# Vector-engine ordering of the edge-aggregation bookkeeping (marking equal sources, computing scatter indices) around the message pipeline in the mixed phase

A Trainium2 kernel in raw Bass, reviewed for correctness before it was run.

## The reference

~~~python
import numpy as np
import jax
import jax.numpy as jnp
def _softmax(x, axis=-1):
    return jax.nn.softmax(x, axis=axis)
def _gelu(x):
    return jax.nn.gelu(x, approximate=True)
def _silu(x):
    return jax.nn.silu(x)
def _sigmoid(x):
    return jax.nn.sigmoid(x)
def _layernorm(x, axis=-1, eps=1e-05):
    m = jnp.mean(x, axis=axis, keepdims=True)
    v = jnp.var(x, axis=axis, keepdims=True)
    return (x - m) / jnp.sqrt(v + eps)
def _scatter_add(tgt, idx, src, axis=0):
    return tgt.at[idx].add(src)
def _segment_sum(src, seg, n):
    return jax.ops.segment_sum(src, seg, n)
kernel_name = 'mk_gnn_resnorm_d1_gnn_r64_8cc6f9'
def setup_inputs(seed: int=0):
    np.random.seed(seed)
    _w = jnp.asarray
    def _rec_inputs():
        import jax
        import jax.numpy as jnp
        _gk = jax.random.key(seed)
        x = -0.000202 + 1 * jax.random.normal(jax.random.fold_in(_gk, 1), (100000, 128), jnp.float32)
        src = jax.random.randint(jax.random.fold_in(_gk, 2), (50000,), 0, 100000, jnp.int32)
        dst = jnp.minimum((100000 * jax.random.uniform(jax.random.fold_in(_gk, 3), (50000,)) ** 2.0).astype(jnp.int32), 99999)
        _o = jnp.argsort(dst, stable=True)
        src = src[_o]
        dst = dst[_o]
        edge_attr_20 = -8.62073e-06 + 0.999901 * jax.random.normal(jax.random.fold_in(_gk, 12), (50000, 20), jnp.float32)
        edge_weight = jax.random.uniform(jax.random.fold_in(_gk, 13), (50000,), jnp.float32, 0.0, 0.999999)
        return (x, src, dst, edge_attr_20, edge_weight)
    x, src, dst, edge_attr_20, edge_weight = _rec_inputs()
    def _L0_gnn_setup():
        import jax, jax.numpy as jnp
        import numpy as np
        N_ATOMS = 50000
        N_EDGES = 25000
        N_ATOM_BASIS = 128
        N_RBF = 20
        N_FILTERS = 128
        LOG2 = 0.6931471805599453
        def ssp(x):
            return jax.nn.softplus(x) - LOG2
        key = jax.random.key(seed)
        ks = jax.random.split(key, 16)
        x = jax.random.normal(ks[0], (N_ATOMS, N_ATOM_BASIS), dtype=jnp.float32)
        f_ij = jax.random.normal(ks[1], (N_EDGES, N_RBF), dtype=jnp.float32)
        rcut_ij = jax.random.uniform(ks[2], (N_EDGES,), dtype=jnp.float32)
        idx_i = jnp.sort(jax.random.randint(ks[3], (N_EDGES,), 0, N_ATOMS))
        idx_j = jax.random.randint(ks[4], (N_EDGES,), 0, N_ATOMS)
        s = lambda fi: 1.0 / np.sqrt(fi)
        W_in2f = jax.random.normal(ks[5], (N_ATOM_BASIS, N_FILTERS), dtype=jnp.float32) * s(N_ATOM_BASIS)
        W_f1 = jax.random.normal(ks[6], (N_RBF, N_FILTERS), dtype=jnp.float32) * s(N_RBF)
        b_f1 = jnp.zeros((N_FILTERS,), dtype=jnp.float32)
        W_f2 = jax.random.normal(ks[7], (N_FILTERS, N_FILTERS), dtype=jnp.float32) * s(N_FILTERS)
        b_f2 = jnp.zeros((N_FILTERS,), dtype=jnp.float32)
        W_o1 = jax.random.normal(ks[8], (N_FILTERS, N_ATOM_BASIS), dtype=jnp.float32) * s(N_FILTERS)
        b_o1 = jnp.zeros((N_ATOM_BASIS,), dtype=jnp.float32)
        W_o2 = jax.random.normal(ks[9], (N_ATOM_BASIS, N_ATOM_BASIS), dtype=jnp.float32) * s(N_ATOM_BASIS)
        b_o2 = jnp.zeros((N_ATOM_BASIS,), dtype=jnp.float32)
        return {'x': x, 'f_ij': f_ij, 'rcut_ij': rcut_ij, 'idx_i': idx_i, 'idx_j': idx_j, 'W_in2f': W_in2f, 'W_f1': W_f1, 'b_f1': b_f1, 'W_f2': W_f2, 'b_f2': b_f2, 'W_o1': W_o1, 'b_o1': b_o1, 'W_o2': W_o2, 'b_o2': b_o2}
    _L0_gnn_all = _L0_gnn_setup()
    _L0_gnn_in = {k: v for k, v in _L0_gnn_all.items() if k in ('W_in2f', 'W_f1', 'b_f1', 'W_f2', 'b_f2', 'W_o1', 'b_o1', 'W_o2', 'b_o2')}
    del _L0_gnn_all
    return {'x': x, 'src': src, 'dst': dst, 'edge_attr_20': edge_attr_20, 'edge_weight': edge_weight, 'L0_gnn_W_in2f': _L0_gnn_in['W_in2f'], 'L0_gnn_W_f1': _L0_gnn_in['W_f1'], 'L0_gnn_b_f1': _L0_gnn_in['b_f1'], 'L0_gnn_W_f2': _L0_gnn_in['W_f2'], 'L0_gnn_b_f2': _L0_gnn_in['b_f2'], 'L0_gnn_W_o1': _L0_gnn_in['W_o1'], 'L0_gnn_b_o1': _L0_gnn_in['b_o1'], 'L0_gnn_W_o2': _L0_gnn_in['W_o2'], 'L0_gnn_b_o2': _L0_gnn_in['b_o2']}
def reference(x, src, dst, edge_attr_20, edge_weight, L0_gnn_W_in2f, L0_gnn_W_f1, L0_gnn_b_f1, L0_gnn_W_f2, L0_gnn_b_f2, L0_gnn_W_o1, L0_gnn_b_o1, L0_gnn_W_o2, L0_gnn_b_o2):
    import jax
    import jax.numpy as jnp
    def _L0_gnn_ref(x, f_ij, rcut_ij, idx_i, idx_j, W_in2f, W_f1, b_f1, W_f2, b_f2, W_o1, b_o1, W_o2, b_o2):
        import jax, jax.numpy as jnp
        import numpy as np
        N_ATOMS = 50000
        N_EDGES = 25000
        N_ATOM_BASIS = 128
        N_RBF = 20
        N_FILTERS = 128
        LOG2 = 0.6931471805599453
        def ssp(x):
            return jax.nn.softplus(x) - LOG2
        h = x @ W_in2f
        Wij = ssp(f_ij @ W_f1 + b_f1) @ W_f2 + b_f2
        Wij = Wij * rcut_ij[:, None]
        x_ij = h[idx_j] * Wij
        agg = jax.ops.segment_sum(x_ij, idx_i, num_segments=h.shape[0])
        out = ssp(agg @ W_o1 + b_o1) @ W_o2 + b_o2
        return out
    x = _layernorm(x + _L0_gnn_ref(x, edge_attr_20, edge_weight, src, dst, L0_gnn_W_in2f, L0_gnn_W_f1, L0_gnn_b_f1, L0_gnn_W_f2, L0_gnn_b_f2, L0_gnn_W_o1, L0_gnn_b_o1, L0_gnn_W_o2, L0_gnn_b_o2), axis=-1)
    return x
_drawn_inputs = setup_inputs
def setup_inputs(seed=0):
    import zlib
    import numpy as np
    out = dict(_drawn_inputs(seed))
    spreads = {'L0_gnn_b_f1': (0.0, 0.727),
     'L0_gnn_b_f2': (0.0, 0.336),
     'L0_gnn_b_o1': (0.0, 0.1),
     'L0_gnn_b_o2': (0.0, 0.1)}
    factors = {}
    for name, (base, spread) in spreads.items():
        noise = np.random.default_rng([zlib.crc32(name.encode()), seed]).standard_normal(out[name].shape)
        drawn = base * np.exp(spread * noise) if base else spread * noise
        out[name] = jnp.asarray(drawn.astype(out[name].dtype))
    for name, factor in factors.items():
        out[name] = (out[name] * factor).astype(out[name].dtype)
    return out
~~~

## The kernel before

This version passed the check below.

~~~python
import concourse.bass as bass
from concourse import mybir
from contextlib import ExitStack
def gnn_resnorm_kernel(nc, x, dstT, src, srcT, attrT, weightT, W_in2f, W_f1, b_f1, W_f2, b_f2,
                       W_o1, b_o1, W_o2, b_o2, out):
    f32, bf16, i32 = mybir.dt.float32, mybir.dt.bfloat16, mybir.dt.int32
    ALU = mybir.AluOpType
    ACT = mybir.ActivationFunctionType
    N, F = x.shape
    R, E = attrT.shape
    TE, NTILES = dstT.shape
    T = 4
    GE = T * TE
    NG = E // GE
    U = 4
    V = 8
    V0 = 2
    VS = 4
    NI = NG // U
    LEAD = 12
    NM = NI - LEAD
    assert NI * U == NG and NG * GE == E and NTILES * TE == E and F == 128
    MIX = tuple((j, (2 * j, 2 * j + 1)) for j in range(U))
    LAST_BACKS = NG + V0 - V * (NM - 1)
    RING = (LEAD + 1) * U
    assert V == 2 * U and V % VS == 0 and V0 % 2 == 0 and V0 == len(MIX[0][1]) and 0 < LAST_BACKS <= V
    DUMP = GE
    CN = 12
    Q = CN // 4
    NCH = N // (128 * CN)
    NPP = NCH * CN
    ND = 128 * NPP
    TP, TN = 80, 2
    assert ND + TP * TN == N
    NS = 4
    KN = NCH // NS
    assert Q * NS % 6 == 0
    assert NCH == KN * NS + 1
    LOG2 = 0.6931471805599453
    EPS = 1e-5
    assert N + DUMP < (1 << 24)
    agg_dram = nc.dram_tensor("agg_dram", [N + DUMP, F], f32, kind="Internal").ap()
    ZN = 12
    NZ = (N + DUMP) // (128 * ZN)
    ZREST = N + DUMP - NZ * 128 * ZN
    assert ZREST % ZN == 0 and ZREST // ZN <= 128
    def chunked(a):
        return a[0:ND, :].rearrange("(p c) f -> p (c f)", c=NPP)
    def rest(a):
        return a[ND:N, :].rearrange("(p c) f -> p (c f)", c=TN)
    x_ch, agg_ch, out_ch = chunked(x), chunked(agg_dram), chunked(out)
    def wait(engine, semaphore, count):
        if not isinstance(count, int) or count > 0:
            engine.wait_ge(semaphore, count)
    def after(i, j):
        return (i, j + 1) if j + 1 < U else (i + 1, 0)
    def before(i, j):
        return (i, j - 1) if j > 0 else (i - 1, U - 1)
    ctx = ExitStack()
    with ctx:
        def sb(name, shape, dt=f32):
            return ctx.enter_context(nc.sbuf_tensor(name, shape, dt))
        def sem(name):
            return ctx.enter_context(nc.semaphore(name))
        w_in = sb("w_in", [F, F])
        w_f1 = sb("w_f1", [R, F])
        w_f2 = sb("w_f2", [F, F])
        w_o1 = sb("w_o1", [F, F])
        w_o2 = sb("w_o2", [F, F])
        bf1_col = sb("bf1_col", [F, 1])
        bo1_col = sb("bo1_col", [F, 1])
        bf2_col = sb("bf2_col", [F, 1])
        bo2_row = sb("bo2_row", [1, F])
        cf_col = sb("cf_col", [F, 1])
        c_row = sb("c_row", [1, F])
        c_parts = sb("c_parts", [1, 3, F], bf16)
        c3 = sb("c3", [3, T, F], bf16)
        ones3 = sb("ones3", [3, 128], bf16)
        neg_bf1, neg_bo1 = sb("neg_bf1", [F, 1]), sb("neg_bo1", [F, 1])
        left_f1, left_o1 = sb("left_f1", [F, 1]), sb("left_o1", [F, 1])
        ident = sb("ident", [128, 128])
        zeros = sb("zeros", [128, ZN * F])
        weight = sb("weight", [TE, NTILES])
        src_col = sb("src_col", [TE, NTILES], i32)
        src_f = sb("src_f", [TE, NTILES])
        dump_i = sb("dump_i", [TE, T], i32)
        dump = sb("dump", [TE, T])
        not_after = sb("not_after", [TE, GE])
        dst_all = sb("dst_all", [TE, NTILES], i32)
        dst_idx = [sb(f"dst_idx{j}", [TE, T], i32) for j in range(U)]
        attr = [sb(f"attr{j}", [R, GE]) for j in range(U)]
        xg = [sb(f"xg{j}", [TE, T, F]) for j in range(U)]
        e1 = sb("e1", [F, GE])
        s1 = [sb(f"s1_{k}", [F, GE]) for k in range(2)]
        xt = [sb(f"xt{k}", [F, GE]) for k in range(2)]
        h = sb("h", [F, GE])
        mt = [sb(f"mt{k}", [F, GE]) for k in range(2)]
        msg = sb("msg", [128, RING * T * F])
        src_row = [sb(f"src_row{v}", [128, GE], i32) for v in range(VS)]
        SAME_AT = [TE * t * (t + 1) // 2 for t in range(T + 1)]
        same = [sb(f"same{k}", [TE, SAME_AT[T]]) for k in range(2)]
        rank = [sb(f"rank{k}", [TE, T]) for k in range(2)]
        dumped = sb("dumped", [TE, T])
        agg_idx = [sb(f"agg_idx{v}", [TE, T], i32) for v in range(VS)]
        sums = [sb(f"sums{v}", [TE, T, F]) for v in range(VS)]
        xn, an, rows_out = ([msg[:, n * CN * F:(n + 1) * CN * F].rearrange("p (c f) -> p c f", c=CN)
                         for n in range(a, a + NS)] for a in (0, NS, 2 * NS))
        s2 = [sb(f"s2_{k}", [F, 512]) for k in range(2)]
        e2 = [sb(f"e2_{k}", [F, 512]) for k in range(3)]
        stats = sb("stats", [128, CN, 6])
        dmean = sb("dmean", [128, CN])
        msum = [sb(f"msum{k}", [128, CN]) for k in range(2)]
        m2 = sb("m2", [128, CN])
        var = [sb(f"var{k}", [128, CN]) for k in range(2)]
        rstd0 = [sb(f"rstd0_{k}", [128, CN]) for k in range(2)]
        newton = sb("newton", [128, CN])
        rstd = [sb(f"rstd{k}", [128, CN]) for k in range(2)]
        nmean = [sb(f"nmean{k}", [128, CN]) for k in range(2)]
        bank = [ctx.enter_context(nc.psum_tensor(f"bank{n}", [128, 512], f32)) for n in range(8)]
        z1_ps, xt_ps, h_ps, w_ps, m_ps, sum_ps = bank[0:6]
        c_ps = bank[7]
        z2_ps, y_ps = bank[0:3], bank[3:5]
        weights_in = sem("weights_in")
        edges_in = sem("edges_in")
        c3_in = sem("c3_in")
        dst_in = sem("dst_in")
        src_in = [sem(f"src_in{v}") for v in range(VS)]
        attr_in = [sem(f"attr_in{j}") for j in range(U)]
        xg_in = [sem(f"xg_in{j}") for j in range(U)]
        zeroed = sem("zeroed")
        added = sem("added")
        xn_in = [sem(f"xn_in{s}") for s in range(NS)]
        an_in = [sem(f"an_in{s}") for s in range(NS)]
        out_done = [sem(f"out_done{s}") for s in range(NS)]
        zeros_set = sem("zeros_set")
        pool_consts = sem("pool_consts")
        dve_consts = sem("dve_consts")
        left_ready = sem("left_ready")
        split_step = sem("split_step")
        c_parts_ready = sem("c_parts_ready")
        idx_ready = sem("idx_ready")
        gather_turns = sem("gather_turns")
        add_turns = sem("add_turns")
        z1_ready = sem("z1_ready")
        abs1_ready = sem("abs1_ready")
        e1_ready = sem("e1_ready")
        l1_ready = sem("l1_ready")
        s1_ready = sem("s1_ready")
        xtp_ready = sem("xtp_ready")
        xt_ready = sem("xt_ready")
        hp_ready = sem("hp_ready")
        h_ready = sem("h_ready")
        w_ready = sem("w_ready")
        mt_ready = sem("mt_ready")
        mp_ready = sem("mp_ready")
        msg_ready = sem("msg_ready")
        same_ready = sem("same_ready")
        dumped_ready = sem("dumped_ready")
        agg_idx_ready = sem("agg_idx_ready")
        sump_ready = sem("sump_ready")
        sums_ready = sem("sums_ready")
        z2_ready = sem("z2_ready")
        abs2_ready = sem("abs2_ready")
        e2_ready = sem("e2_ready")
        l2_ready = sem("l2_ready")
        s2_ready = sem("s2_ready")
        y_ready = sem("y_ready")
        xy_ready = sem("xy_ready")
        stats_ready = sem("stats_ready")
        moments_ready = sem("moments_ready")
        square_ready = sem("square_ready")
        newton_turns = sem("newton_turns")
        newton_1_ready = sem("newton_1_ready")
        newton_2_ready = sem("newton_2_ready")
        var_ready = sem("var_ready")
        lnvar_ready = sem("lnvar_ready")
        rough_ready = sem("rough_ready")
        newton_3_ready = sem("newton_3_ready")
        norm_ready = sem("norm_ready")
        rows_ready = sem("rows_ready")
        normalise_turns = sem("normalise_turns")
        N_WEIGHTS = 9
        def batch(k, s, q, back):
            n = Q * s + q - back
            turns = n // (Q * NS)
            n -= turns * Q * NS
            return NS * (k + turns) + n // Q, n // Q, n % Q, Q * NS * (k + turns) + n
        def b_slot(s, q):
            return (Q * s + q) % 2
        def z_slot(s, q):
            return (Q * s + q) % 3
        def real(*at_batch):
            return not isinstance(at_batch[3], int) or at_batch[3] >= 0
        def node_loop(engine, step):
            for s in range(NS):
                for q in range(Q):
                    step(0, s, q)
            with engine.Fori(1, KN) as k:
                for s in range(NS):
                    for q in range(Q):
                        step(k, s, q)
            for q in range(Q):
                step(KN, 0, q)
        LAST = (KN, 0, Q - 1)
        REST = Q * NCH
        RS, RB = 1, REST % 2
        block = ctx.enter_context(nc.Block())
        @block.sync
        def _(sp):
            sp.dma_start(dst_all[:, :], dstT).then_inc(dst_in, 16)
            for j in range(U):
                sp.dma_start(attr[j][:, :], attrT[:, j * GE:(j + 1) * GE]).then_inc(attr_in[j], 16)
            for t, a in ((w_f1, W_f1), (w_in, W_in2f), (w_f2, W_f2), (w_o1, W_o1), (w_o2, W_o2)):
                sp.dma_start(t[:, :], a).then_inc(weights_in, 16)
            sp.dma_start(bf1_col[:, :], b_f1.rearrange("(p a) -> p a", a=1)).then_inc(weights_in, 16)
            sp.dma_start(bo1_col[:, :], b_o1.rearrange("(p a) -> p a", a=1)).then_inc(weights_in, 16)
            sp.dma_start(bf2_col[:, :], b_f2.rearrange("(p a) -> p a", a=1)).then_inc(weights_in, 16)
            sp.dma_start(bo2_row[:, :], b_o2.rearrange("(a n) -> a n", a=1)).then_inc(weights_in, 16)
            sp.dma_start(weight[:, :], weightT).then_inc(edges_in, 16)
            sp.dma_start(src_col[:, :], srcT).then_inc(edges_in, 16)
            for v in range(VS):
                slot = (v + V0) % VS
                sp.dma_start(src_row[slot][:, :], src[v * GE:(v + 1) * GE].partition_broadcast(128)).then_inc(src_in[slot], 16)
            def next_front(i, j):
                sp.wait_ge(z1_ready, U * i + j + 1)
                sp.dma_start(attr[j][:, :], attrT[:, bass.ds((i + 1) * U * GE + j * GE, GE)]).then_inc(attr_in[j], 16)
            def next_back(s, b):
                m = V * s - V0 + b
                sp.wait_ge(same_ready, m + 1)
                sp.dma_start(src_row[b % VS][:, :],
                             src[bass.ds((m + VS) * GE, GE)].partition_broadcast(128)).then_inc(src_in[b % VS], 16)
            zero_ch = agg_dram[0:NZ * 128 * ZN, :].rearrange("(p c) f -> p (c f)", p=128)
            sp.wait_ge(zeros_set, 1)
            sp.dma_start(agg_dram[NZ * 128 * ZN:N + DUMP, :].rearrange("(p c) f -> p (c f)", c=ZN),
                         zeros[0:ZREST // ZN, :]).then_inc(zeroed, 16)
            def zero(n):
                sp.dma_start(zero_ch[:, bass.ds(n * ZN * F, ZN * F)], zeros[:, :]).then_inc(zeroed, 16)
            for n in range(NZ % LEAD):
                zero(n)
            with sp.Fori(0, LEAD) as i:
                for j in range(U):
                    for n in range(j * (NZ // LEAD) // U, (j + 1) * (NZ // LEAD) // U):
                        zero(i * (NZ // LEAD) + NZ % LEAD + n)
                    next_front(i, j)
            sp.wait_ge(c_parts_ready, 1)
            for t in range(T):
                sp.dma_start(c3[:, t, :], c_parts[0:1, :, :]).then_inc(c3_in, 16)
            def both(s, first=False):
                for j, backs in MIX:
                    next_front(LEAD + s, j)
                    for b in backs:
                        if not first or b >= V0:
                            next_back(s, b)
            both(0, first=True)
            with sp.Fori(1, NM - 1) as s:
                both(s)
            for b in range(LAST_BACKS - VS):
                next_back(NM - 1, b)
            def load_x(c, s):
                sp.dma_start(xn[s][:, :, :].rearrange("p c f -> p (c f)"),
                             x_ch[:, bass.ds(c * CN * F, CN * F)]).then_inc(xn_in[s], 16)
            def load_agg(c, s):
                sp.dma_start(an[s][:, :, :].rearrange("p c f -> p (c f)"),
                             agg_ch[:, bass.ds(c * CN * F, CN * F)]).then_inc(an_in[s], 16)
            def store(c, s):
                sp.dma_start(out_ch[:, bass.ds(c * CN * F, CN * F)],
                             rows_out[s][:, :, :].rearrange("p c f -> p (c f)")).then_inc(out_done[s], 16)
            def step(c, s):
                if not isinstance(c, int) or c >= 2:
                    sp.wait_ge(rows_ready, c - 1)
                    store(c - 2, (s - 2) % NS)
                    if not isinstance(c, int) or c + 2 < NCH:
                        load_x(c + 2, (s + 2) % NS)
                sp.wait_ge(z2_ready, Q * (c + 1))
                if not isinstance(c, int) or c + 4 < NCH:
                    load_agg(c + 4, s)
            sp.wait_ge(sump_ready, NG)
            for s in range(2):
                load_x(s, s)
            sp.wait_ge(added, 16 * NTILES)
            for s in range(2):
                load_agg(s, s)
            for s in range(2, NS):
                load_x(s, s)
                load_agg(s, s)
            for s in range(NS):
                step(s, s)
            with sp.Fori(1, KN - 1) as k:
                for s in range(NS):
                    step(NS * k + s, s)
            for s in range(NS):
                step(NS * (KN - 1) + s, s)
                if s == RS:
                    sp.dma_start(an[RS][0:TP, 0:TN, :].rearrange("p c f -> p (c f)"), rest(agg_dram)).then_inc(an_in[RS], 16)
            step(NCH - 1, 0)
            sp.dma_start(xn[RS][0:TP, 0:TN, :].rearrange("p c f -> p (c f)"), rest(x)).then_inc(xn_in[RS], 16)
            sp.wait_ge(rows_ready, NCH - 1)
            store(NCH - 2, (NCH - 2) % NS)
            sp.wait_ge(rows_ready, NCH)
            store(NCH - 1, 0)
            sp.wait_ge(rows_ready, NCH + 1)
            sp.dma_start(rest(out), rows_out[RS][0:TP, 0:TN, :].rearrange("p c f -> p (c f)")).then_inc(out_done[RS], 16)
            for s in range(NS):
                sp.wait_ge(out_done[s], 16 * (KN + (s in (0, RS))))
        @block.gpsimd
        def _(pool):
            def gather(i, j, tiles):
                for t in tiles:
                    pool.indirect_dma_start(
                        out=xg[j][:, t, :], out_offset=None, in_=x,
                        in_offset=bass.IndirectOffsetOnAxis(ap=dst_idx[j][:, t:t + 1], axis=0),
                    ).then_inc(xg_in[j], 16)
            def ready_to_gather(i, j):
                pool.wait_ge(idx_ready, U * i + j + 1)
                wait(pool, xtp_ready, U * (i - 1) + j + 1)
                pool.sem_inc(gather_turns, 1)
            def add(s, b):
                m = V * s - V0 + b
                pool.wait_ge(agg_idx_ready, m + 1)
                pool.wait_ge(sums_ready, m + 1)
                wait(pool, added, 16 * T * m)
                pool.sem_inc(add_turns, 1)
                for t in range(T):
                    pool.indirect_dma_start(
                        out=agg_dram, in_=sums[b % VS][:, t, :], in_offset=None,
                        out_offset=bass.IndirectOffsetOnAxis(ap=agg_idx[b % VS][:, t:t + 1], axis=0),
                        compute_op=ALU.add,
                    ).then_inc(added, 16)
            nc.gpsimd.memset(ident[:, :], 0.0).then_inc(pool_consts, 1)
            nc.gpsimd.memset(not_after[:, :], 1.0).then_inc(pool_consts, 1)
            ready_to_gather(0, 0)
            gather(0, 0, range(T))
            pool.wait_ge(pool_consts, 2)
            pool.affine_select(out=ident[:, :], in_=ident[:, :], compare_op=ALU.not_equal, fill=1.0,
                               base=0, pattern=[[-1, 128]], channel_multiplier=1).then_inc(pool_consts, 1)
            pool.affine_select(out=not_after[:, :], in_=not_after[:, :], compare_op=ALU.is_ge, fill=0.0,
                               base=GE - TE, pattern=[[-1, GE]], channel_multiplier=1).then_inc(pool_consts, 1)
            pool.iota(dump_i[:, :], pattern=[[TE, T]], base=N, channel_multiplier=1).then_inc(pool_consts, 1)
            for j in range(1, U):
                ready_to_gather(0, j)
                gather(0, j, range(T))
            with pool.Fori(1, LEAD + 1) as i:
                for j in range(U):
                    ready_to_gather(i, j)
                    gather(i, j, range(T))
            pool.wait_ge(zeroed, 16 * (NZ + 1))
            pool.sem_inc(add_turns, 1)
            def add_and_gather(s, first=False):
                for b in range(V):
                    if not first or b >= V0:
                        add(s, b)
                    for g in range(b * U * T // V, (b + 1) * U * T // V):
                        if g % T == 0:
                            ready_to_gather(LEAD + s + 1, g // T)
                        gather(LEAD + s + 1, g // T, (g % T,))
            add_and_gather(0, first=True)
            with pool.Fori(1, NM - 1) as s:
                add_and_gather(s)
            for b in range(LAST_BACKS):
                add(NM - 1, b)
            def normalise(c, s, stores, P=128, C=CN):
                r0, nt = rstd0[s % 2][0:P, 0:C], newton[0:P, 0:C]
                pool.wait_ge(rough_ready, c + 1)
                pool.sem_inc(newton_turns, 1)
                nc.gpsimd.tensor_tensor(nt, r0, r0, ALU.mult).then_inc(newton_1_ready, 1)
                nc.gpsimd.tensor_scalar(nmean[s % 2][0:P, 0:C], msum[s % 2][0:P, 0:C], -0.5, None, ALU.mult)
                pool.wait_ge(newton_1_ready, c + 1)
                pool.sem_inc(newton_turns, 1)
                nc.gpsimd.tensor_tensor(nt, nt, var[s % 2][0:P, 0:C], ALU.mult).then_inc(newton_2_ready, 1)
                pool.wait_ge(newton_2_ready, c + 1)
                pool.sem_inc(newton_turns, 1)
                nc.gpsimd.tensor_scalar(nt, nt, -0.5 / F, 1.5, ALU.mult, ALU.add).then_inc(newton_3_ready, 1)
                pool.wait_ge(newton_3_ready, c + 1)
                pool.sem_inc(newton_turns, 1)
                nc.gpsimd.tensor_tensor(rstd[s % 2][0:P, 0:C], nt, r0, ALU.mult).then_inc(norm_ready, 1)
                wait(pool, out_done[s], 16 * stores)
                pool.wait_ge(norm_ready, c + 1)
                pool.sem_inc(normalise_turns, 1)
                for r in range(C):
                    last = nc.gpsimd.tensor_scalar(rows_out[s][0:P, r, :], xn[s][0:P, r, :], nmean[s % 2][0:P, r:r + 1],
                                                   rstd[s % 2][0:P, r:r + 1], ALU.add, ALU.mult)
                last.then_inc(rows_ready, 1)
            for s in range(NS):
                normalise(s, s, 0)
            with pool.Fori(1, KN) as k:
                for s in range(NS):
                    normalise(NS * k + s, s, k)
            normalise(NCH - 1, 0, KN)
            normalise(NCH, RS, KN, TP, TN)
        @block.tensor
        def _(pe):
            pe.wait_ge(weights_in, 16 * N_WEIGHTS)
            pe.wait_ge(dve_consts, 1)
            nc.tensor.matmul(c_ps[:, F:F + 1], w_f2[:, :], left_f1[:, :], start=True, stop=True)
            nc.tensor.matmul(c_ps[0:1, 0:F], left_o1[:, :], w_o2[:, :], start=True, stop=True).then_inc(left_ready, 1)
            pe.wait_ge(pool_consts, 5)
            def filter_in(i, j):
                n = U * i + j
                pe.wait_ge(attr_in[j], 16 * (i + 1))
                wait(pe, s1_ready, n)
                nc.tensor.matmul(z1_ps[:, 0:GE], w_f1[:, :], attr[j][:, :], start=True, stop=True).then_inc(z1_ready, 1)
                pe.wait_ge(xg_in[j], 16 * T * (i + 1))
                wait(pe, xt_ready, n)
                for t in range(T):
                    last = nc.tensor.transpose(xt_ps[:, t * TE:(t + 1) * TE], xg[j][:, t, :], ident[0:TE, 0:TE])
                last.then_inc(xtp_ready, 1)
            def message(i, j):
                n = U * i + j
                pe.wait_ge(xt_ready, n + 1)
                wait(pe, h_ready, n)
                nc.tensor.matmul(h_ps[:, 0:GE], w_in[:, :], xt[j % 2][:, :], start=True, stop=True).then_inc(hp_ready, 1)
                wait(pe, mt_ready, n)
                pe.wait_ge(s1_ready, n + 1)
                nc.tensor.matmul(w_ps[:, 0:GE], w_f2[:, :], s1[j % 2][:, :], start=True, stop=True).then_inc(w_ready, 1)
            def message_out(i, j):
                n = U * i + j
                pe.wait_ge(mt_ready, n + 1)
                wait(pe, msg_ready, n)
                for t in range(T):
                    last = nc.tensor.matmul(m_ps[0:TE, t * F:(t + 1) * F], mt[j % 2][:, t * TE:(t + 1) * TE],
                                            w_o1[:, :], start=True, stop=True)
                last.then_inc(mp_ready, 1)
            def sum_group(s, b):
                m = V * s - V0 + b
                pe.wait_ge(same_ready, m + 1)
                wait(pe, sums_ready, m)
                for t in range(T):
                    for u in range(t, T):
                        last = nc.tensor.matmul(
                            sum_ps[0:TE, t * F:(t + 1) * F],
                            same[b % 2][:, SAME_AT[u] + t * TE:SAME_AT[u] + (t + 1) * TE],
                            msg[0:TE, bass.ds((m % RING) * (T * F) + u * F, F)], start=(u == t), stop=(u == T - 1))
                last.then_inc(sump_ready, 1)
            def front(i, j, first=False, last=False):
                if not last:
                    filter_in(*after(i, j))
                message(i, j)
                if not first:
                    message_out(*before(i, j))
            filter_in(0, 0)
            for j in range(U):
                front(0, j, first=(j == 0))
            with pe.Fori(1, LEAD) as i:
                for j in range(U):
                    front(i, j)
            def both(s, first=False):
                for j, backs in MIX:
                    front(LEAD + s, j)
                    for b in backs:
                        if not first or b >= V0:
                            sum_group(s, b)
            both(0, first=True)
            with pe.Fori(1, NM - 1) as s:
                both(s)
            for j in range(U):
                front(NI - 1, j, last=(j == U - 1))
            message_out(NI - 1, U - 1)
            for b in range(LAST_BACKS):
                sum_group(NM - 1, b)
            pe.wait_ge(sums_ready, NG)
            pe.wait_ge(c3_in, 16 * T)
            def transpose_agg(c, s, q, b, k, P=128, tiles=4):
                pe.wait_ge(an_in[s], 16 * (k + 1))
                wait(pe, s2_ready, b - 2)
                for t in range(tiles):
                    last = nc.tensor.transpose(z2_ps[z_slot(s, q)][:, t * P:(t + 1) * P], an[s][0:P, 4 * q + t, :],
                                               ident[0:P, 0:P])
                last.then_inc(z2_ready, 1)
            def update(c, s, q, b, P=128, tiles=4):
                pe.wait_ge(s2_ready, b + 1)
                wait(pe, xy_ready, b - 1)
                p = b_slot(s, q)
                nc.tensor.matmul(y_ps[p][0:P, 0:tiles * F], ones3[:, 0:P], c3[:, 0:tiles, :].rearrange("p t f -> p (t f)"),
                                 start=True, stop=False, skip_group_check=True)
                for t in range(tiles):
                    last = nc.tensor.matmul(y_ps[p][0:P, t * F:(t + 1) * F], s2[p][:, t * P:(t + 1) * P], w_o2[:, :],
                                            start=False, stop=(t == tiles - 1), skip_group_check=True)
                last.then_inc(y_ready, 1)
            def step(k, s, q):
                transpose_agg(*batch(k, s, q, 0), k)
                if real(*batch(k, s, q, 2)):
                    update(*batch(k, s, q, 2))
            node_loop(pe, step)
            the_rest = (NCH, RS, 0, REST)
            transpose_agg(*the_rest, KN, TP, TN)
            update(*batch(*LAST, 1))
            update(*batch(*LAST, 0))
            update(*the_rest, TP, TN)
        @block.scalar
        def _(act):
            act.preload_act_table_set("natural_log_exp_and_others")
            act.wait_ge(weights_in, 16 * N_WEIGHTS)
            def abs1(i, j):
                n = U * i + j
                act.wait_ge(z1_ready, n + 1)
                wait(act, s1_ready, n)
                nc.scalar.activation(e1[:, :], z1_ps[:, 0:GE], ACT.Abs, bias=bf1_col[:, :]).then_inc(abs1_ready, 1)
            def exp1(i, j):
                act.wait_ge(abs1_ready, U * i + j + 1)
                nc.scalar.activation(e1[:, :], e1[:, :], ACT.Exp, scale=-1.0).then_inc(e1_ready, 1)
            def copy_xt(i, j):
                n = U * i + j
                act.wait_ge(xtp_ready, n + 1)
                wait(act, hp_ready, n - 1)
                nc.scalar.activation(xt[j % 2][:, :], xt_ps[:, 0:GE], ACT.Copy).then_inc(xt_ready, 1)
            def copy_h(i, j):
                n = U * i + j
                act.wait_ge(hp_ready, n + 1)
                wait(act, mt_ready, n)
                nc.scalar.activation(h[:, :], h_ps[:, 0:GE], ACT.Copy).then_inc(h_ready, 1)
            def ln1(i, j):
                act.wait_ge(e1_ready, U * i + j + 1)
                nc.scalar.activation(e1[:, :], e1[:, :], ACT.Ln, bias=1.0).then_inc(l1_ready, 1)
            def copy_sums(s, b):
                m = V * s - V0 + b
                act.wait_ge(sump_ready, m + 1)
                wait(act, added, 16 * T * (m - VS + 1))
                nc.scalar.activation(sums[b % VS][:, :, :].rearrange("p t f -> p (t f)"), sum_ps[0:TE, :],
                                     ACT.Copy).then_inc(sums_ready, 1)
            def front(i, j):
                abs1(*after(i, j))
                exp1(*after(i, j))
                copy_xt(*after(i, j))
                ln1(*after(i, j))
                copy_h(i, j)
            def both(s, first=False):
                for j, backs in MIX:
                    front(LEAD + s, j)
                    for b in backs:
                        if not first or b >= V0:
                            copy_sums(s, b)
            abs1(0, 0)
            exp1(0, 0)
            copy_xt(0, 0)
            ln1(0, 0)
            for j in range(U):
                front(0, j)
            with act.Fori(1, LEAD) as i:
                for j in range(U):
                    front(i, j)
            both(0, first=True)
            with act.Fori(1, NM - 1) as s:
                both(s)
            for j in range(U - 1):
                front(NI - 1, j)
            copy_h(NI - 1, U - 1)
            for b in range(LAST_BACKS):
                copy_sums(NM - 1, b)
            def abs2(c, s, q, b, W=512):
                z = z_slot(s, q)
                act.wait_ge(z2_ready, b + 1)
                wait(act, s2_ready, b - 2)
                nc.scalar.activation(e2[z][:, 0:W], z2_ps[z][:, 0:W], ACT.Abs, bias=bo1_col[:, :]).then_inc(abs2_ready, 1)
            def exp2(c, s, q, b, W=512):
                z = z_slot(s, q)
                act.wait_ge(abs2_ready, b + 1)
                nc.scalar.activation(e2[z][:, 0:W], e2[z][:, 0:W], ACT.Exp, scale=-1.0).then_inc(e2_ready, 1)
            def ln2(c, s, q, b, W=512):
                z = z_slot(s, q)
                act.wait_ge(e2_ready, b + 1)
                nc.scalar.activation(e2[z][:, 0:W], e2[z][:, 0:W], ACT.Ln, bias=1.0).then_inc(l2_ready, 1)
            def rough_rstd(c, s, P=128, C=CN):
                r0 = rstd0[s % 2][0:P, 0:C]
                act.wait_ge(var_ready, c + 1)
                nc.scalar.activation(r0, var[s % 2][0:P, 0:C], ACT.Ln, scale=1.0 / F).then_inc(lnvar_ready, 1)
                act.wait_ge(lnvar_ready, c + 1)
                nc.scalar.activation(r0, r0, ACT.Exp, scale=-0.5).then_inc(rough_ready, 1)
            def step(k, s, q):
                for stage, back in ((abs2, 0), (ln2, 1), (exp2, 0)):
                    if real(*batch(k, s, q, back)):
                        stage(*batch(k, s, q, back))
                c, cs, cq, b = batch(k, s, q, 4)
                if cq == Q - 1 and real(c, cs, cq, b):
                    rough_rstd(c, cs)
            node_loop(act, step)
            the_rest = (NCH, RS, 0, REST)
            abs2(*the_rest, TP * TN)
            ln2(*batch(*LAST, 0))
            exp2(*the_rest, TP * TN)
            rough_rstd(NCH - 2, NS - 1)
            ln2(*the_rest, TP * TN)
            rough_rstd(NCH - 1, 0)
            rough_rstd(NCH, RS, TP, TN)
        @block.vector
        def _(dve):
            dve.wait_ge(dst_in, 16)
            for j in range(U):
                nc.vector.tensor_copy(dst_idx[j][:, :], dst_all[:, j * T:(j + 1) * T]).then_inc(idx_ready, 1)
            nc.vector.memset(zeros[:, :], 0.0).then_inc(zeros_set, 1)
            nc.vector.memset(ones3[:, :], 1.0)
            dve.wait_ge(weights_in, 16 * N_WEIGHTS)
            nc.vector.tensor_scalar(neg_bf1[:, :], bf1_col[:, :], -1.0, None, ALU.mult)
            nc.vector.tensor_scalar(neg_bo1[:, :], bo1_col[:, :], -1.0, None, ALU.mult)
            nc.vector.tensor_scalar(left_f1[:, :], bf1_col[:, :], -LOG2, None, ALU.add)
            nc.vector.tensor_scalar(left_o1[:, :], bo1_col[:, :], -LOG2, None, ALU.add).then_inc(dve_consts, 1)
            dve.wait_ge(left_ready, 1)
            nc.vector.tensor_tensor(cf_col[:, :], c_ps[:, F:F + 1], bf2_col[:, :], ALU.add).then_inc(dve_consts, 1)
            nc.vector.tensor_tensor(c_row[:, :], c_ps[0:1, 0:F], bo2_row[:, :], ALU.add).then_inc(split_step, 1)
            for part in range(3):
                dve.wait_ge(split_step, 1 + 2 * part)
                nc.vector.tensor_copy(c_parts[:, part, :], c_row[:, :]).then_inc(
                    c_parts_ready if part == 2 else split_step, 1)
                if part < 2:
                    dve.wait_ge(split_step, 2 + 2 * part)
                    nc.vector.tensor_tensor(c_row[:, :], c_row[:, :], c_parts[:, part, :],
                                            ALU.subtract).then_inc(split_step, 1)
            dve.wait_ge(edges_in, 16 * 2)
            nc.vector.tensor_copy(src_f[:, :], src_col[:, :]).then_inc(dve_consts, 1)
            dve.wait_ge(pool_consts, 5)
            nc.vector.tensor_copy(dump[:, :], dump_i[:, :]).then_inc(dve_consts, 1)
            dve.wait_ge(dve_consts, 4)
            def next_indices(i, j):
                dve.wait_ge(xg_in[j], 16 * T * (i + 1))
                nc.vector.tensor_copy(dst_idx[j][:, :], dst_all[:, bass.ds(T * (U * i + U + j), T)]).then_inc(idx_ready, 1)
            def softplus1(i, j):
                n = U * i + j
                dve.wait_ge(l1_ready, n + 1)
                wait(dve, w_ready, n - 1)
                nc.vector.scalar_tensor_tensor(s1[j % 2][:, :], z1_ps[:, 0:GE], neg_bf1[:, :], e1[:, :],
                                               ALU.max, ALU.add).then_inc(s1_ready, 1)
            def message(i, j):
                n = U * i + j
                dve.wait_ge(h_ready, n + 1)
                dve.wait_ge(w_ready, n + 1)
                wait(dve, mp_ready, n - 1)
                nc.vector.scalar_tensor_tensor(mt[j % 2][:, :], w_ps[:, 0:GE], cf_col[:, :], h[:, :],
                                               ALU.add, ALU.mult).then_inc(mt_ready, 1)
            def weigh(i, j):
                n = U * i + j
                dve.wait_ge(mp_ready, n + 1)
                for t in range(T):
                    last = nc.vector.tensor_scalar(
                        msg[0:TE, bass.ds((n % RING) * (T * F) + t * F, F)], m_ps[0:TE, t * F:(t + 1) * F],
                        weight[:, bass.ds(T * n + t, 1)], None, ALU.mult)
                last.then_inc(msg_ready, 1)
            def mark(s, b):
                m = V * s - V0 + b
                dve.wait_ge(src_in[b % VS], 16 * (V // VS * s + (b - V0) // VS + 1))
                wait(dve, sump_ready, m - 1)
                for u in range(T):
                    last = nc.vector.scalar_tensor_tensor(
                        same[b % 2][:, SAME_AT[u]:SAME_AT[u + 1]], src_row[b % VS][0:TE, 0:TE * (u + 1)],
                        src_f[:, bass.ds(T * m + u, 1)], not_after[:, GE - TE * (u + 1):GE],
                        ALU.is_equal, ALU.mult, accum_out=rank[b % 2][:, u:u + 1])
                last.then_inc(same_ready, 1)
            def index(s, b):
                m = V * s - V0 + b
                dve.wait_ge(same_ready, m + 1)
                nc.vector.scalar_tensor_tensor(dumped[:, :], rank[b % 2][:, :], 1.5, dump[:, :],
                                               ALU.is_gt, ALU.mult).then_inc(dumped_ready, 1)
                dve.wait_ge(dumped_ready, m + 1)
                wait(dve, added, 16 * T * (m - VS + 1))
                nc.vector.tensor_tensor(agg_idx[b % VS][:, :], dumped[:, :], src_f[:, bass.ds(T * m, T)],
                                        ALU.max).then_inc(agg_idx_ready, 1)
            def front(i, j, first=False):
                next_indices(i, j)
                softplus1(*after(i, j))
                message(i, j)
                if not first:
                    weigh(*before(i, j))
            def both(s, first=False):
                for j, backs in MIX:
                    front(LEAD + s, j)
                    for b in backs:
                        if not first or b >= V0:
                            mark(s, b)
                            index(s, b)
            softplus1(0, 0)
            for j in range(U):
                front(0, j, first=(j == 0))
            with dve.Fori(1, LEAD) as i:
                for j in range(U):
                    front(i, j)
            both(0, first=True)
            with dve.Fori(1, NM - 1) as s:
                both(s)
            for j in range(U):
                if j < U - 1:
                    softplus1(NI - 1, j + 1)
                message(NI - 1, j)
                weigh(*before(NI - 1, j))
            weigh(NI - 1, U - 1)
            for b in range(LAST_BACKS):
                mark(NM - 1, b)
                index(NM - 1, b)
            def softplus2(c, s, q, b, W=512):
                p, z = b_slot(s, q), z_slot(s, q)
                dve.wait_ge(l2_ready, b + 1)
                wait(dve, y_ready, b - 1)
                nc.vector.scalar_tensor_tensor(s2[p][:, 0:W], z2_ps[z][:, 0:W], neg_bo1[:, :], e2[z][:, 0:W],
                                               ALU.max, ALU.add).then_inc(s2_ready, 1)
            def residual(c, s, q, b, loads, P=128, tiles=4):
                rows = xn[s][0:P, 4 * q:4 * q + tiles, :]
                if q == 0:
                    dve.wait_ge(xn_in[s], 16 * loads)
                dve.wait_ge(y_ready, b + 1)
                nc.vector.tensor_tensor(rows, y_ps[b_slot(s, q)][0:P, 0:tiles * F].rearrange("p (t f) -> p t f", t=tiles),
                                        rows, ALU.add).then_inc(xy_ready, 1)
            def statistics(c, s, q, b, P=128, tiles=4):
                dve.wait_ge(xy_ready, b + 1)
                for r in range(4 * q, 4 * q + tiles):
                    last = nc.vector.bn_stats(stats[0:P, r, :], xn[s][0:P, r, :])
                last.then_inc(stats_ready, 1)
            def moments(c, s, P=128, C=CN):
                mean_e, m2_e, mean_o, m2_o = (stats[0:P, 0:C, m] for m in (1, 2, 4, 5))
                dve.wait_ge(stats_ready, Q * (c + 1) if P == 128 else REST + 1)
                wait(dve, norm_ready, c - 1)
                nc.vector.tensor_tensor(dmean[0:P, 0:C], mean_e, mean_o, ALU.subtract)
                nc.vector.tensor_tensor(msum[s % 2][0:P, 0:C], mean_e, mean_o, ALU.add)
                nc.vector.scalar_tensor_tensor(m2[0:P, 0:C], m2_e, F * EPS, m2_o, ALU.add, ALU.add).then_inc(moments_ready, 1)
            def square_dmean(c, s, P=128, C=CN):
                dve.wait_ge(moments_ready, c + 1)
                nc.vector.tensor_tensor(dmean[0:P, 0:C], dmean[0:P, 0:C], dmean[0:P, 0:C], ALU.mult).then_inc(square_ready, 1)
            def variance(c, s, P=128, C=CN):
                dve.wait_ge(square_ready, c + 1)
                nc.vector.scalar_tensor_tensor(var[s % 2][0:P, 0:C], dmean[0:P, 0:C], F / 4.0, m2[0:P, 0:C],
                                               ALU.mult, ALU.add).then_inc(var_ready, 1)
            def chunk_work(k, s, q, parts):
                for back, part in parts:
                    c, cs, cq, b = batch(k, s, q, back)
                    if cq == Q - 1 and real(c, cs, cq, b):
                        part(c, cs)
            def step(k, s, q):
                if real(*batch(k, s, q, 1)):
                    softplus2(*batch(k, s, q, 1))
                chunk_work(k, s, q, ((3, moments),))
                if real(*batch(k, s, q, 2)):
                    turn = k if Q * s + q >= 2 else k - 1
                    residual(*batch(k, s, q, 2), turn + 1)
                chunk_work(k, s, q, ((3, square_dmean),))
                if real(*batch(k, s, q, 2)):
                    statistics(*batch(k, s, q, 2))
                chunk_work(k, s, q, ((3, variance),))
            node_loop(dve, step)
            the_rest, last = (NCH, RS, 0, REST), (NCH - 1, 0)
            softplus2(*batch(*LAST, 0))
            residual(*batch(*LAST, 1), KN + 1)
            statistics(*batch(*LAST, 1))
            softplus2(*the_rest, TP * TN)
            residual(*batch(*LAST, 0), KN + 1)
            statistics(*batch(*LAST, 0))
            for part in (moments, square_dmean, variance):
                part(*last)
            residual(*the_rest, KN + 1, TP, TN)
            statistics(*the_rest, TP, TN)
            for part in (moments, square_dmean, variance):
                part(NCH, RS, TP, TN)
def kernel(x, src, dst, edge_attr_20, edge_weight, L0_gnn_W_in2f, L0_gnn_W_f1, L0_gnn_b_f1, L0_gnn_W_f2,
           L0_gnn_b_f2, L0_gnn_W_o1, L0_gnn_b_o1, L0_gnn_W_o2, L0_gnn_b_o2):
    import numpy as _np
    import concourse.bacc as _bacc
    from concourse import mybir as _mybir
    from concourse.bass_utils import run_bass_kernel_spmd as _run
    TILE = 125
    def tiled(a):
        return _np.ascontiguousarray(_np.asarray(a).reshape(-1, TILE).T)
    arrays = {
        "x": x, "dstT": tiled(dst), "src": src, "srcT": tiled(src),
        "attrT": _np.asarray(edge_attr_20).T, "weightT": tiled(edge_weight),
        "W_in2f": L0_gnn_W_in2f, "W_f1": L0_gnn_W_f1, "b_f1": L0_gnn_b_f1, "W_f2": L0_gnn_W_f2,
        "b_f2": L0_gnn_b_f2, "W_o1": L0_gnn_W_o1, "b_o1": L0_gnn_b_o1, "W_o2": L0_gnn_W_o2, "b_o2": L0_gnn_b_o2,
    }
    arrays = {k: _np.ascontiguousarray(v) for k, v in arrays.items()}
    nc = _bacc.Bacc("TRN2", target_bir_lowering=False, num_devices=1)
    args = [nc.dram_tensor(k, a.shape, _mybir.dt.from_np(a.dtype), kind="ExternalInput").ap()
            for k, a in arrays.items()]
    out = nc.dram_tensor("out", arrays["x"].shape, _mybir.dt.float32, kind="ExternalOutput").ap()
    gnn_resnorm_kernel(nc, *args, out)
    r = _run(nc, [arrays], core_ids=[0])
    return r.results[0]["out"]
~~~

## The change

In the mixed phase the Vector engine interleaves the forward message work of one group with the backward bookkeeping of two earlier groups. The change issues both `mark` calls ahead of `front`, so that the `same` matrices are ready when TensorE reaches its two `sum_group` calls, and leaves both `index` calls after `front`. The mark-to-index latency and the wait on earlier scatter-adds are then covered by the message work. The two-deep `same` and `rank` buffers hold the pair of groups in between.

~~~diff
--- before.py
+++ after.py
@@ -659,13 +659,14 @@
                 if not first:
                     weigh(*before(i, j))
             def both(s, first=False):
                 for j, backs in MIX:
+                    backs = [b for b in backs if not first or b >= V0]
+                    for b in backs:
+                        mark(s, b)
                     front(LEAD + s, j)
                     for b in backs:
-                        if not first or b >= V0:
-                            mark(s, b)
-                            index(s, b)
+                        index(s, b)
             softplus1(0, 0)
             for j in range(U):
                 front(0, j, first=(j == 0))
             with dve.Fori(1, LEAD) as i:
~~~

## The check

The check is the build for the chip, then a run in the instruction-level simulator with its race detector on. The run must end, and the outputs must be finite and agree with the reference within bounds. The ways it can end:

A. it passes
B. a data race: two accesses to the same memory (SBUF, PSUM or DRAM) that nothing orders, a PSUM bank conflict among them
C. a semaphore race: a wait that different increments can meet, or an increment or clear that is not ordered with a wait and can change what the wait sees
D. deadlock or hang: instructions wait on each other for ever, whether the build finds the cycle, the simulator stops, or the run times out
E. NaN or inf turns up in an output or on the way
F. wrong values: finite, but they differ from the reference by more than the check allows
G. a read of memory that was never written or still holds another tile's data, or an access out of bounds
H. the build refuses the kernel: no space, an operand or instruction that the hardware rules do not allow, or a check of the builder such as low-precision accumulation
I. the chip stops the program with an error

## The review, before the run

Numbers: E=50000 and GE=500, so NG=100, NI=25, LEAD=12, NM=13, RING=52 and LAST_BACKS=6. Write m0 = 8s-2+2j. The DVE order per j is now mark(m0), mark(m0+1), front(12+s, j), index(m0), index(m0+1).

**Deadlock.** mark(m0+1) waits for `sump_ready` >= m0, which is sum_group(m0-1).
- TensorE reaches it after its front(i, j-1). That needs softplus1(i, j-1), message(i, j-2) and weigh(i, j-3), all of which precede the new mark on DVE.
- sum_group(m0-1) also needs `sums_ready` m0-1. Its copy, copy_sums(m0-2), needs the adds up to group m0-6, whose indices were computed long before.
- The source rows for m0+1 come from next_back(m0-3), whose own wait is met by mark(m0-3).
- index(m0+1) waits for add(m0-3), as it did before the change. No cycle found.

**`same`.** mark(m0+1) overwrites the half read by sum_group(m0-1). `wait(dve, sump_ready, m - 1)` covers it exactly.

**`rank`.** Two marks fill the two halves, and index reads each one after `same_ready`. The next overwrite, mark(m0+2), follows index(m0), whose reader was waited on through `dumped_ready`. Safe.

**`msg` into sum_group.** TensorE can learn that `msg` is written through `same_ready` if weigh(m) precedes mark(m) on DVE. The tightest case is s=11, j=3, where mark(93) now runs before front(23,3). The last weigh by then is front(23,2)'s `weigh(*before(i, j))`, group 93. It holds with no slack. Earlier trips have more, and the tail marks run after every weigh.

**`msg` ring reuse.** weigh(47+4s+j) needs sum_group(4s+j-5) finished. The marks now ahead of it have waited for groups up to 8s+2j-3. Safe.

**`src_row`/`src_in`.** SP reloads a slot only after `same_ready` m+1, one load per slot in flight, and the counts are unchanged.

**First trip.** j=0 has an empty `backs`; j=1 starts at m=0 and 1 with non-positive waits skipped. The number of marks and indices is unchanged.

**`agg_idx`.** It has four slots, and `wait(dve, added, 16 * T * (m - VS + 1))` still guards each one.

**`dumped`: least trusted.** This tile is single-buffered. index(m) writes it, waits on `dumped_ready`, then reads it in `tensor_tensor(agg_idx..., dumped..., ALU.max)`. index(m+1) writes it again.

In the old order mark(m+1) stood between the two calls. The wait `dve.wait_ge(same_ready, m + 1)` in index(m+1) was therefore met by an instruction later in the DVE queue than the read of `dumped`, so it proved that the read had finished.

Now both marks completed before `front`, so that wait is already satisfied when index(m0+1) begins. Nothing waits for `agg_idx_ready` on DVE either. The next `scalar_tensor_tensor(dumped...)` is issued directly behind the `tensor_tensor` that still reads `dumped`. This happens from s=0, j=1 onward, for every pair.

The Trainium skill's Vector engine page says the pipeline drain is no completion fence between dependent DVE instructions; its measurements are of read-after-write. An in-order datapath would probably give right values here, since the reader starts first. The question is whether the detector accepts program order for a write after a read. Every other same-engine reuse in this kernel (`dmean`, `m2`, `stats`, `newton` and `rank` among them) is covered by a semaphore on the reader or on a later instruction. This one no longer is. A second `dumped` buffer, or a wait on `agg_idx_ready`, would close it.

**Numerics, shapes and build.** The operands and instructions are the same as before, with no new allocation.

Chances: A 38%, B 53%, C 2%, D 3%, E 0.5%, F 2%, G 0.5%, H 0.5%, I 0.5%.

Forecast: B

## The result

The version failed with a data race.

~~~text
RaceCondition: Single-core race (core 0)
WRITE(dumped) without proper synchronization with prior op READ(dumped) which is DVE instruction #376, but this WRITE is only synchronized with DVE instructions through #375.
Prior Instruction I-3940 : DVE TensorTensor wait:S[dumped_ready]>=1 out=[dt.int32@agg_idx2_set:[[4, 125], [1, 4]]] in=[dt.float32@dumped_set:[[4, 125], [1, 4]], dt.float32@src_f_set:[[400, 125], [1, 4]]] op=AluOpType.max  update:S[agg_idx_ready]++1
Current Instruction I-3942 : DVE TensorScalarPtr wait:S[same_ready]>=2 out=[dt.float32@dumped_set:[[4, 125], [1, 4]]] in=[dt.float32@rank1_set:[[4, 125], [1, 4]], 1.5, dt.float32@dump_set:[[4, 125], [1, 4]]] op0=AluOpType.is_gt reverse0=False op1=AluOpType.mult reverse1=False apply_transpose=False is_tensor_scalar_addr=False is_scalar_tensor_tensor=True is_tensor_tensor_scan=False negate_second_output=False  update:S[dumped_ready]++1
~~~

## The repair

A later version passed the same check. Against the failing version:

~~~diff
--- before.py
+++ after.py
@@ -100,7 +100,7 @@
         SAME_AT = [TE * t * (t + 1) // 2 for t in range(T + 1)]
         same = [sb(f"same{k}", [TE, SAME_AT[T]]) for k in range(2)]
         rank = [sb(f"rank{k}", [TE, T]) for k in range(2)]
-        dumped = sb("dumped", [TE, T])
+        dumped = [sb(f"dumped{k}", [TE, T]) for k in range(2)]
         agg_idx = [sb(f"agg_idx{v}", [TE, T], i32) for v in range(VS)]
         sums = [sb(f"sums{v}", [TE, T, F]) for v in range(VS)]
         xn, an, rows_out = ([msg[:, n * CN * F:(n + 1) * CN * F].rearrange("p (c f) -> p c f", c=CN)
@@ -646,11 +646,11 @@
             def index(s, b):
                 m = V * s - V0 + b
                 dve.wait_ge(same_ready, m + 1)
-                nc.vector.scalar_tensor_tensor(dumped[:, :], rank[b % 2][:, :], 1.5, dump[:, :],
+                nc.vector.scalar_tensor_tensor(dumped[b % 2][:, :], rank[b % 2][:, :], 1.5, dump[:, :],
                                                ALU.is_gt, ALU.mult).then_inc(dumped_ready, 1)
                 dve.wait_ge(dumped_ready, m + 1)
                 wait(dve, added, 16 * T * (m - VS + 1))
-                nc.vector.tensor_tensor(agg_idx[b % VS][:, :], dumped[:, :], src_f[:, bass.ds(T * m, T)],
+                nc.vector.tensor_tensor(agg_idx[b % VS][:, :], dumped[b % 2][:, :], src_f[:, bass.ds(T * m, T)],
                                         ALU.max).then_inc(agg_idx_ready, 1)
             def front(i, j, first=False):
                 next_indices(i, j)
~~~

## Which parts matter

Each of these was run through the same check:

- only the part of the repair at lines 649 to 649 (from `nc.vector.scalar_tensor_tensor(dumped[:, :], rank[b % 2][:, :], 1.5, d`) of the failing version: was refused by the build ("IndexError: too many indices for AP: access pattern is 1-dimensional, but 2 were indexed /   line 584, in gnn_resnorm_kernel: @block.vector /   line 675, in _: both(0, first=True)")
- only the part of the repair at lines 653 to 653 (from `nc.vector.tensor_tensor(agg_idx[b % VS][:, :], dumped[:, :], src_f[:, `) of the failing version: was refused by the build ("IndexError: too many indices for AP: access pattern is 1-dimensional, but 2 were indexed /   line 584, in gnn_resnorm_kernel: @block.vector /   line 675, in _: both(0, first=True)")
- the repair without its part at lines 103 to 103 (from `dumped = sb("dumped", [TE, T])`) of the failing version: was refused by the build ("IndexError: too many indices for AP: access pattern is 1-dimensional, but 2 were indexed /   line 584, in gnn_resnorm_kernel: @block.vector /   line 675, in _: both(0, first=True)")

## Why

**The fault.** `dumped = sb("dumped", [TE, T])` is a single tile. Each `index` call writes it with `scalar_tensor_tensor(dumped[:, :], rank[b % 2][:, :], ...)` and then reads it in the `tensor_tensor` that fills `agg_idx[b % VS]`. The next `index` writes it again. That second write needs proof that the read has finished.

Before the change the order on the Vector engine was mark(m), index(m), mark(m+1), index(m+1). The second `index` opens with `dve.wait_ge(same_ready, m + 1)`, where `m` is its own group. The last instruction of mark(m+1) meets that wait, and it stood behind the read of `dumped` in the queue. So a wait meant for `rank` also ordered the reuse of `dumped`.

The changed `both` issues the two marks, then `front`, then the two indices. Both `same_ready` increments now come from instructions ahead of the read. The wait is still there and its count is still right, but it no longer says anything about that read.

**The message.** The trip can be counted out.
- The reader writes `agg_idx2` and waits for `dumped_ready` >= 1, so m = 0, s = 0, b = 2.
- The writer reads `rank1` and waits for `same_ready` >= 2, so m = 1, b = 3.
- At s = 0 the first two values of b are skipped by `first`, so this is the first pair executed, at j = 1.

The reader is #376, and the writer is ordered only through #375. This fits the last useful wait, `dve.wait_ge(dumped_ready, m + 1)` inside index(0, 2), which covers the write of `dumped` just ahead of the read. That #375 is that write is inferred from the waits; the message does not print #375. The reader's own increment goes to `agg_idx_ready`, for which the Vector engine never waits.

By the code, the same hole exists in every later pair of the mixed phase. The detector stopped at the first. It does not exist from one pair to the next, because the next pair's marks stand behind the earlier reads. Nor does it exist in the tail loop, which still runs mark and index alternately.

**The repair.** It makes `dumped` a list of two tiles and picks one by `b % 2` in the write and in the read. `m = V * s - V0 + b` has the parity of b, so consecutive groups always use different halves.

A half is written again only at index(m+2). By then the Vector engine has waited in index(m+1) for `dumped_ready`, whose increment comes from an instruction behind the read in index(m). Within the pair the two calls no longer share a `dumped` tile. This is a cure: the conflicting access is gone and the reuse that remains is ordered. The new order of marks, `front` and indices is kept.

**The part runs.** All three were refused by the build with the same `IndexError`, because `dumped[b % 2]` on a single tile leaves a 1-dimensional pattern for the second index. They show that neither use can change without the allocation; that the allocation cannot change alone was not run, but follows from the code, since a list takes no `[:, :]`. None reached the detector, so they do not separate the three lines by their effect on the race.

A wait on `agg_idx_ready` ahead of the second write should also order the pair; not run. The memory in conflict is `dumped`; the repair leaves the allocations and guards of `same`, `rank`, `msg`, `src_row` and `agg_idx` unchanged.

**Not settled.** The failing version's output values are not shown.

## On a chip

Harm on a chip is not shown. The Trainium skill's page "VectorE: DVE Perf Modes" reports stale data for read-after-write without a semaphore, but nothing for a write that follows a read, and the skill's page "PSUM — Partial Sum Buffer" gives the Vector queue as strict FIFO, so the four-column read starts first. If the write did overtake it, group m would choose its dump rows by the ranks of group m+1, and where those ranks differ sums could be lost or go to wrong rows; this follows from the code only.

## The review in hindsight

The review forecast B and named the tile, the two instructions and the first trip, s=0, j=1, which the message confirms.

The step that decided it was asking of the wait in `index` which instruction meets it in each order: "it proved that the read had finished" before the change, and "that wait is already satisfied when index(m0+1) begins" after it. It then checked that nothing on the Vector engine waits for `agg_idx_ready`. The first remedy it proposed, a second `dumped` buffer, is the repair that passed.

It left 38% for a pass because it could not tell whether the detector accepts program order on one engine. Its own remark that the other same-engine reuses are all covered by a semaphore was the best evidence in the code on that point, and it was used.

The safe findings on `same`, `rank`, `msg` and the ring agree with the repair, which passes without touching them. No real flaw.

## What to carry to other kernels

When calls on one engine are reordered, list every single-buffered scratch tile that they share and ask which wait orders the next write behind the last read. A wait can guard a tile that it does not name, simply because its increment comes from an instruction behind the reader; moving that instruction ahead leaves the count right and the guard gone. In this run the detector did not accept program order on the Vector engine for a write after a read: look for a wait that covers the reader, or a second buffer whose reuse such a wait covers.
